# A change to a kernel

A Trainium2 kernel in raw Bass. Each change is traced through the code before it is run; then its result is given, and at the end why.

## The inputs

From the reference program:

~~~python
kernel_name = 'mk_decoder_postln_d1_seqx_r8_3e6045'
~~~

The reference program's inputs, by name, type and shape:

~~~text
x: float32 [4, 256, 256]
itok_BxS_13_99985: int32 [4, 256]
ctx_2048: float32 [4, 256, 256]
L0_attn_Win: float32 [12320, 256]
L0_attn_Wout: float32 [256, 2048]
L0_attn_A_log: float32 [32]
L0_attn_dt_bias: float32 [32]
L0_attn_conv_w_x: float32 [32, 64, 4]
L0_attn_conv_w_b: float32 [32, 128, 4]
L0_attn_conv_w_c: float32 [32, 128, 4]
L0_ffn_gate_w: float32 [16, 256]
L0_ffn_w_gate: float32 [16, 176, 256]
L0_ffn_w_up: float32 [16, 176, 256]
L0_ffn_w_down: float32 [16, 256, 176]
L0_ffn_sw_gate: float32 [176, 256]
L0_ffn_sw_up: float32 [176, 256]
L0_ffn_sw_down: float32 [256, 176]
L0_ffn_expert_bias: float32 [16]
~~~

## The kernel

This version passes the check below. Parts that the changes do not touch are left out, as marked.

~~~python
import concourse.bass as bass
from concourse import mybir
from contextlib import ExitStack
F32 = mybir.dt.float32
F32R = mybir.dt.float32r
BF16 = mybir.dt.bfloat16
I32 = mybir.dt.int32
ALU = mybir.AluOpType
ACT = mybir.ActivationFunctionType
AX = mybir.AxisListType
P = 128
NB, T, D = 4, 256, 256
NT = NB * T
TB = NT // P
KD = D // P
H, HP, N, TAPS = 32, 64, 128, 4
NPAIR = H // 2
# ... lines 18 to 21 left out
TAPS_OF = [[(slice(h, h + 1), s) for h in (0, 1) for s in (1, 2, 3)] if m == 0 else
           [(slice(0, 2), 1), (slice(0, 2), 2), (slice(0, 1), 3), (slice(1, 2), 3)] for m in range(NCONV)]
# ... lines 24 to 27 left out
EX = 4
VOCAB = 12500
TPE = VOCAB // EX
NE, FF = 16, 176
FH = FF // 2
ME = NE + 1
GW = 2 * FF
RW = KD * GW + 2 * D
PICKS = 2
NBLK = (PICKS * NT - NE) // P + NE
TBS = (NT - EX) // P + EX
NPR = (TBS + 1) // 2
ITEMS = TBS + NBLK
RES = D + 4
EARLY = 8
# ... lines 43 to 48 stand in the diff
LN_EPS = 1e-5
RMS_EPS = 1e-6
def build_layer(nc, xT, x, winT, wdtT, a_log, dt_bias, woutT, ids, ctxT, gateT, ebias, wsh, wgu, wdn, out):
    x1_dram = nc.dram_tensor("x1_scratch", (NT, D), F32, kind="Internal").ap()
    x2_dram = nc.dram_tensor("x2_scratch", (TBS * P, D), F32, kind="Internal").ap()
    res_dram = nc.dram_tensor("res_scratch", (TBS * P, RES), F32, kind="Internal").ap()
    ys_dram = nc.dram_tensor("ys_scratch", (NBLK * P, D), F32, kind="Internal").ap()
    cum_dram = nc.dram_tensor("cum_scratch", (H, NT), F32, kind="Internal").ap()
    with ExitStack() as ctx:
        def sb(name, shape, dt=F32):
            return ctx.enter_context(nc.sbuf_tensor(name, shape, dt))
        def sem(name):
# ... lines 61 to 69 stand in the diff
        cum_b = sb("cum_b", [P, 2, 2, NT])
        dt_tok = sb("dt_tok", [P, TB, H])
        cum_tok = sb("cum_tok", [P, TB, H])
        ident = sb("ident", [P, P])
# ... lines 74 to 82 left out
        ln_v = sb("ln_v", [P, 2, 2])
        with ExitStack() as mixer:
            x_hi, x_lo, w_hi, w_lo, decay, y_hi, y_lo = (mixer.enter_context(nc.sbuf_tensor(name, shape, dt)) for name, shape, dt in
                                             (("x_hi", [P, KD, NT], F32R), ("x_lo", [P, KD, NT], F32R),
# ... lines 87 to 94 stand in the diff
        u_tok = sb("u_tok", [P, 2, FF])
        h_T = sb("h_T", [FH, 2, 2, P])
        y_blk = sb("y_blk", [P, NW, D])
        xT_raw = y_all[:, 0:2, :]
        wdt = y_all[:, 2, 0:KD * H].rearrange("p (k h) -> p k h", k=KD)
        dt_e, dt_l, dt_ch, dt_da, dt_cum = (y_all[0:H, 3 + i, :] for i in range(5))
        conv_f = conv[:, :, :, :].rearrange("p a b t -> p (a b t)")
        at = [0]
# ... lines 103 to 118 stand in the diff
        w_sh = w_raw[:, :, :].rearrange("p r w -> p (r w)")[:, 0:RW]
        row = [0]
        def take(n):
            row[0] += n
            return y_all[:, 11:16, :].rearrange("p a t -> p (a t)")[:, row[0] - n:row[0]]
# ... lines 124 to 129 left out
        logit, ew, rank, pos = (take(TBS * NE).rearrange("p (b e) -> p b e", b=TBS) for _ in range(4))
        mine = [take(TBS * NE).rearrange("p (b e) -> p b e", b=TBS) for _ in range(PICKS)]
        cum, over = (take(NE * TBS) for _ in range(2))
        n_blk, cum_blk, first_blk = (take(NE) for _ in range(3))
        lmax, slot_sum = (take(TBS) for _ in range(2))
        meta = take(TBS * 4).rearrange("p (b c) -> p b c", b=TBS)
        slot, slot_r, slot_j = (take(PICKS * TBS).bitcast(I32) for _ in range(3))
# ... lines 137 to 141 left out
        in_blk = take(PICKS * TBS * NBLK)
        in_blk_pb = take(PICKS * TBS * NBLK).bitcast(BF16).rearrange("p (s c j) -> p s c j", c=2, j=NBLK)
        slot_t = take(PICKS * TB).bitcast(I32)
        e_pick, w_pick = (take(PICKS * TB).rearrange("p (k b) -> p k b", k=PICKS) for _ in range(2))
        lsum, lrec = (take(TB) for _ in range(2))
        at2 = [0]
        def take_c(n):
            at2[0] += n
# ... lines 150 to 155 stand in the diff
        goes_on_x = take_c(EX * TB)
        b_of_x = take_c(TB * TBS)
        ids_tok = take_c(TB).bitcast(I32)
        own_x, rank_x, pos_x, cut_x = (take_c(TB * EX).rearrange("p (b e) -> p b e", b=TB) for _ in range(4))
        cum_x, over_x = (take_c(EX * TB) for _ in range(2))
        n_blk_x, cum_blk_x, first_blk_x = (take_c(EX) for _ in range(3))
        slot_x, slot_rx, slot_jx = (take_c(TB).bitcast(I32) for _ in range(3))
        blk_le_x = take_c(TBS * EX).rearrange("p (j e) -> p j e", j=TBS)
        blk_nx = take_c(TBS)
        blk_ex, tok_x = (take_c(TBS).bitcast(I32) for _ in range(2))
        tab_x = take_c(3 * TBS)
        in_x = take_c(TB * TBS)
        in_x_pb = take_c(TB * 3 * TBS // 2).bitcast(BF16).rearrange("p (s c j) -> p s c j", c=3, j=TBS)
        is_x = take_c(TB * P // 2).bitcast(BF16).rearrange("p (k t) -> p k t", t=P)
        valid, no_slot = (take_c(TBS) for _ in range(2))
        var_e, minus_h, root, root_a, root_b = (take_c(EARLY) for _ in range(5))
        ln_m2 = take_c(TBS * 2).rearrange("p (j c) -> p j c", j=TBS)
        ln_v2 = take_c(2 * TBS).rearrange("p (c j) -> p c j", c=2)
        ln_r = xs[:, 0:4, :].rearrange("p (r a) d -> p r (a d)", r=2)
        names = ("ld_x ld_c z_const st_cum d_x d_dt a_dt s_dt s_dtT d_dtT "
                 "w_split u_done p_arg p_lo s_done xt_done y_done ms_done "
                 "a_copy a_z a_silu a_decay a_sq a_ln a_rs "
# ... lines 178 to 194 stand in the diff
                e.wait_ge(s, value)
        def steps(e, step, after_first=None):
            step(0, 0, True, False, False)
            if after_first:
                after_first()
            step(1, 1, True, True, False)
            with e.Fori(0, (NPAIR - 2) // 2) as k:
                step(k * 2 + 2, 0, True, True, True)
                step(k * 2 + 3, 1, True, True, True)
            step(NPAIR, 0, False, True, True)
            step(NPAIR + 1, 1, False, False, True)
        def half_read(n, f):
# ... lines 207 to 209 left out
            return S["v_tap"], n * TAP_N + TAP_AT[m] + 1 + [
                i for i, (on, s) in enumerate(TAPS_OF[m]) if s == TAPS - 1 and on.start == h][0]
        def normed(j):
            if j < EARLY:
                return S["n1p"], j + 1
            return S["n1"], j + 1 - EARLY
# ... lines 216 to 224 left out
        def _(sp):
# ... lines 226 to 232 left out
            def load_cum(n, par):
                row = cum_dram[bass.ds(2 * n, 2), :].rearrange("(o h) t -> o h t", o=1)
                sp.dma_start(cum_b[:, par, :, :], row.broadcast_to([P, 2, NT])).then_inc(ld_cum[par], 16)
# ... lines 236 to 242 left out
            with sp.Fori(0, (NPAIR - 2) // 2) as k:
# ... lines 244 to 249 left out
            sp.wait_ge(S["u_done"], NPAIR * 2 * NTILE)
            sp.dma_start(wo_sb[:, :, :], woutT.rearrange("(i p) d -> p i d", p=P)).then_inc(S["ld_wo"], 16)
            def load_down(hf):
                n = NE * 2 * D // 2
                sp.dma_start(w_dn[:, hf * n:(hf + 1) * n], wdn[:, hf * n:(hf + 1) * n]).then_inc(S["ld_dn"], 16)
            sp.wait_ge(S["p_arg"], NPAIR * 3 * NB)
            sp.dma_start(ids_tok, ids).then_inc(S["ld_id"], 16)
            sp.wait_ge(S["v_m"], NPAIR * UNITS)
            sp.wait_ge(S["s_done"], NPAIR * UNITS)
# ... lines 259 to 278 stand in the diff
                sp.dma_start(w_gu[:, c * n_gu:(c + 1) * n_gu], wgu[:, c * n_gu:(c + 1) * n_gu]
                             ).then_inc(S["ld_gu"], 16)
            for j in range(TBS):
                sp.wait_ge(*normed(j))
                sp.dma_start(x2_dram[j * P:(j + 1) * P, :], xg[:, j, :]).then_inc(S["st_x2"], 16)
            for j in range(TBS):
                sp.wait_ge(S["p_res"], j + 1)
                sp.dma_start(res_dram[j * P:(j + 1) * P, 0:D], xg[:, j, :]).then_inc(S["st_res"], 16)
            sp.wait_ge(S["v_meta"], 2)
            sp.dma_start(res_dram[:, D:RES].rearrange("(j p) c -> p j c", p=P), meta[:, :, :]).then_inc(S["st_res"], 16)
# ... lines 289 to 293 left out
            for b in range(TB):
                sp.wait_ge(S["n2"], b + 1)
                sp.dma_start(out[b * P:(b + 1) * P, :], o_tok[:, b, :]).then_inc(S["st_out"], 16)
            sp.wait_ge(S["st_out"], 16 * TB)
        @block.gpsimd
        def _(pool):
# ... lines 300 to 305 left out
            link(pool.memset(ident[:, :], 0.0))
# ... lines 307 to 318 left out
            def split(n, par):
# ... lines 320 to 323 left out
                pool.tensor_tensor(w_hi[:, par, :], raw, zero[:, :].broadcast_to([P, KD * PW]), ALU.add).then_inc(S["w_split"], 1)
# ... lines 325 to 327 left out
            def log_decay(q, qp, b):
# ... lines 329 to 332 left out
                for j, (c, t) in enumerate(((0, T), (T, SC))):
                    pool.tensor_tensor(decay[:, 2 * b:2 * b + 2, c:t],
                                       cum_b[:, qp, :, b * T + j * P:(b + 1) * T],
                                       cum_tok[:, 2 * b + j, bass.ds(q * 2, 2)].unsqueeze(2)
                                       .broadcast_to([P, 2, t - c]), ALU.subtract).then_inc(S["p_arg"], 1)
                ge(pool, S["p_arg"], q * 12 + 3 * b + 2)
                diag = decay[:, 2 * b:2 * b + 2, :].rearrange("p h (j t) -> p h j t", t=P)[:, :, 0:3:2, :]
                pool.tensor_tensor(diag, diag, mask[:, :].unsqueeze(1).unsqueeze(1).broadcast_to([P, 2, 2, P]),
                                   ALU.add).then_inc(S["p_arg"], 1)
            def norm(p, pp, g):
# ... lines 343 to 346 left out
                pool.tensor_tensor(dst, z_gate[:, pp, h], y_rs[:, g, :], ALU.mult).then_inc(S["v_y"], 1)
            def low_part(p, g):
                ge(pool, S["a_sq"], 2 * (p * 2 + g + 1))
                pool.tensor_tensor(y_lo[:, :], y_sq[:, :], y_hi[:, :].bitcast(F32), ALU.subtract).then_inc(S["p_lo"], 1)
# ... lines 351 to 375 left out
            with pool.Fori(0, (NPAIR - 4) // 2) as k:
                step(k * 2 + 2, 0, True, True, True, True)
                step(k * 2 + 3, 1, True, True, True, True)
            step(NPAIR - 2, 0, True, True, True, True)
            step(NPAIR - 1, 1, False, True, True, True)
            step(NPAIR, 0, False, True, True, False)
            step(NPAIR + 1, 1, False, False, True, False)
            pool.wait_ge(S["p_arg"], NPAIR * 3 * NB)
# ... lines 384 to 398 left out
                            allow_small_or_imprecise_dtypes=True))
            clink(pool.iota(b_of_x, pattern=[[1, TB], [0, TBS]], base=0, channel_multiplier=0,
                            allow_small_or_imprecise_dtypes=True))
            clink(pool.iota(b_of, pattern=[[0, PICKS], [1, TBS], [0, NBLK]], base=0, channel_multiplier=0,
# ... lines 403 to 408 stand in the diff
                               ).then_inc(S["p_xpb"], 1)
            pool.tensor_tensor(in_x_pb[:, :, 1, :], ix, b_of_x.rearrange("p (s j) -> p s j", j=TBS), ALU.mult
                               ).then_inc(S["p_xpb"], 1)
            pool.tensor_tensor(in_x_pb[:, :, 2, :], ix, ix, ALU.mult).then_inc(S["p_xpb"], 1)
            pool.wait_ge(S["v_xtok"], 1)
            pool.wait_ge(S["st_x1"], 16 * TB)
# ... lines 415 to 422 stand in the diff
                rk[0] += 1
                ins.then_inc(S["p_root"], 1)
                pool.wait_ge(S["p_root"], rk[0])
            for c in range(2):
                g = slice(c * EARLY // 2, (c + 1) * EARLY // 2)
                pool.wait_ge(S["v_root"], c + 1)
                root_link(pool.tensor_scalar(minus_h[:, g], var_e[:, g], -0.5, None, ALU.mult))
                for _ in range(3):
                    root_link(pool.tensor_tensor(root_a[:, g], minus_h[:, g], root[:, g], ALU.mult))
                    root_link(pool.tensor_tensor(root_b[:, g], root_a[:, g], root[:, g], ALU.mult))
                    root_link(pool.tensor_scalar(root_a[:, g], root_b[:, g], 1.5, None, ALU.add))
                    root_link(pool.tensor_tensor(root[:, g], root_a[:, g], root[:, g], ALU.mult))
                for j in range(g.start, g.stop):
                    pool.tensor_scalar(xg[:, j, :], xg[:, j, :], ln_m2[:, j, 0:1], root[:, j:j + 1],
                                       ALU.subtract, ALU.mult).then_inc(S["n1p"], 1)
# ... lines 438 to 440 left out
                                   ).then_inc(S["p_h"], 1)
            def gather_block(j):
                if j >= NX:
# ... lines 444 to 450 stand in the diff
                    pool.wait_ge(S["gu_done"], TBS)
                pool.indirect_dma_start(res_tok[:, b, :], None, res_dram,
                                        bass.IndirectOffsetOnAxis(ap=slot_x[:, b:b + 1], axis=0)
                                        ).then_inc(S["ld_res"], 16)
            def add_residual(i):
# ... lines 456 to 458 left out
                pool.tensor_tensor(xg[:, i, :], xg[:, i, :], y_blk[:, i % NW, :], ALU.add).then_inc(S["p_res"], 1)
# ... lines 460 to 470 left out
            for j in range(NX):
# ... lines 472 to 476 left out
            for j in range(NX, NBLK):
# ... lines 478 to 483 left out
            for b in range(TB):
                for k in range(PICKS):
                    pool.indirect_dma_start(y_of[:, k, b, :], None, ys_dram,
# ... lines 487 to 489 left out
        def _(pe):
            pe.wait_ge(S["ld_x"], 16)
            pe.wait_ge(S["ld_c"], 48)
            for hf in range(2):
                for k in range(KD):
                    mm = pe.matmul(ps[0:H, 4 + hf, :], wdt[:, k, :], xT_raw[:, k, hf * 512:(hf + 1) * 512],
                                   start=(k == 0), stop=(k == KD - 1))
            mm.then_inc(S["s_dt"], 1)
            def turn_dt():
                pe.wait_ge(S["d_dt"], 3)
                pe.wait_ge(S["z_const"], 10)
                for i, src in enumerate((dt_l, dt_cum)):
                    for b in range(TB):
                        mm = pe.transpose(ps[:, 4 + i, b * H:(b + 1) * H], src[:, b * P:(b + 1) * P],
                                          ident[0:H, 0:H])
                mm.then_inc(S["s_dtT"], 1)
                pe.wait_ge(S["d_dtT"], 1)
            def out_project(b, first, end):
                if first == 0:
# ... lines 509 to 520 stand in the diff
                    ge(pe, S["a_silu"], q * NCONV + 1)
                    ge(pe, S["v_m"], q * UNITS - 1 + c)
                    for b in range(4):
                        mm = pe.transpose(ps[:, 4 + c, b * P:(b + 1) * P],
                                          conv[:, qp, 0, (4 * c + b) * P:(4 * c + b + 1) * P], ident[:, :])
                    mm.then_inc(S["xt_done"], 1)
                def project(j):
# ... lines 528 to 533 left out
                    for kk in range(KD):
                        w = slice(kk * PW + tile * P, kk * PW + tile * P + P)
                        t = slice(hf * 512, hf * 512 + 512)
                        for wp, xp in ((w_hi, x_hi), (w_hi, x_lo), (w_lo, x_hi)):
                            mm = pe.matmul(ps[:, j % 4, :], wp[:, par, w], xp[:, kk, t],
                                           start=(i == 0), stop=(i == 5))
                            i += 1
                    mm.then_inc(S["u_done"], 1)
# ... lines 542 to 553 left out
                def mix(p, b):
# ... lines 555 to 559 left out
                    for j, (c, t) in enumerate(((0, T), (T, SC))):
                        for h in range(2):
                            ch = slice(h * HP, (h + 1) * HP)
                            mm = pe.matmul(ps[ch, 6 + g, (b % 2) * T + j * P:(b % 2) * T + T], xs[:, 2 * b + j, ch],
                                           decay[:, 2 * b + h, c:t], start=(j == 0), stop=(j == 1),
                                           skip_group_check=True)
                            if j == 1:
                                mm.then_inc(S["y_done"], 1)
# ... lines 568 to 577 left out
                for j in range(2 * NTILE):
                    if front:
                        project(j)
                    if tail and j == 1:
# ... lines 582 to 584 left out
                        if isinstance(n, int) and n == NPAIR + 1:
                            pe.wait_ge(S["a_z"], 2 * NPAIR)
                            out_project(0, 0, NPAIR - 1)
# ... lines 588 to 601 left out
            def ranks_by_id():
                pe.wait_ge(S["p_const"], 4)
                pe.wait_ge(S["v_own"], 1)
                pe.matmul(ps[:, 2, 0:TB * EX].rearrange("p (b e) -> p b e", b=TB), before_w, own_x, start=True, stop=True)
                pe.matmul(ps[:, 3, 0:EX * TB].rearrange("p (e b) -> p e b", e=EX), ones_w,
                          own_x.rearrange("p b e -> p e b"), start=True, stop=True).then_inc(S["s_xrank"], 1)
            def table_by_id():
                pe.wait_ge(S["p_xpb"], 3)
                pe.wait_ge(S["v_xis"], 2)
                for b in range(TB):
                    mm = pe.matmul(ps[:, 2, 0:3 * TBS].rearrange("p (c j) -> p c j", c=3), is_x[:, b, :],
# ... lines 613 to 626 stand in the diff
            def read_ctx(j):
                n = min(4, TBS - j)
                _, got = nc.values_load_multi_w_load_instructions(
                    blk_ex[0:1, j:j + n], engines=[mybir.EngineType.PE], min_val=0, max_val=EX - 1)
# ... lines 631 to 637 stand in the diff
                    mm = pe.transpose(ps[:, 2 + j % 2, k * P:(k + 1) * P], xg[:, j, k * P:(k + 1) * P], ident[:, :])
                mm.then_inc(S["xt1"], 1)
            def ctx_hidden(j):
                pe.wait_ge(S["a_xg"], j + 1)
                if j >= 2:
                    pe.wait_ge(S["v_gx"], j - 1)
                for k in range(KD):
                    mm = pe.matmul(ps[:, 4 + j % 2, 0:D], xgT[:, j % 2, k, :],
                                   ctx_w[:, bass.ds(ctx_of[j], 1), k, :].rearrange("p a w -> p (a w)"),
                                   start=(k == 0), stop=(k == KD - 1))
                mm.then_inc(S["hx_done"], 1)
            def turn_g(j):
                pe.wait_ge(S["v_gx"], j + 1)
                if j >= 2:
                    pe.wait_ge(S["a_gx"], j - 1)
                for k in range(KD):
                    mm = pe.transpose(ps[:, 6 + j % 2, k * P:(k + 1) * P], g_tok[:, j % 2, k * P:(k + 1) * P], ident[:, :])
                mm.then_inc(S["gt_done"], 1)
            def ctx_down(j):
                pe.wait_ge(S["a_gx"], j + 1)
                if j >= 2:
                    pe.wait_ge(S["r1"], j - 1)
                else:
                    pe.wait_ge(S["r0"], TB)
                for k in range(KD):
                    mm = pe.matmul(ps[:, j % 2, 0:D], gT[:, j % 2, k, :],
                                   ctx_w[:, bass.ds(ctx_of[j], 1), k, :].rearrange("p a w -> p (a w)"),
                                   start=(k == 0), stop=(k == KD - 1))
                mm.then_inc(S["o1"], 1)
            def x2_blocks(q):
                return range(2 * q, min(2 * q + 2, TBS))
            def turn_x2(q):
                if q == 0:
                    pe.wait_ge(S["a_xg"], TBS)
                elif q == 2:
                    pe.wait_ge(S["a_gx"], TBS)
                else:
                    pe.wait_ge(S["a_t1"], q if q == 1 else q - 1)
                for j in x2_blocks(q):
                    pe.wait_ge(*normed(j))
                    for k in range(KD):
                        mm = pe.transpose(ps[:, x2_bank(q), k * D + (j % 2) * P:k * D + (j % 2 + 1) * P],
                                          xg[:, j, k * P:(k + 1) * P], ident[:, :])
                mm.then_inc(S["t1"], 1)
            def router(q):
                pe.wait_ge(S["a_t1"], q + 1)
                if q == 0:
                    pe.wait_ge(S["ld_rt"], 32)
                for j in x2_blocks(q):
                    for k in range(KD):
                        mm = pe.matmul(logits_of(j, j + 1), x2T[:, k, j * P:(j + 1) * P], gate_w[:, k, :],
                                       start=(k == 0), stop=(k == KD - 1))
                    mm.then_inc(S["lg_done"], 1)
            def ranks():
                pe.wait_ge(S["p_const"], 11)
                pe.wait_ge(S["v_taken"], 2)
                pe.wait_ge(S["a_t1"], NPR)
# ... lines 695 to 699 left out
            def slot_table():
                pe.wait_ge(S["p_pb"], 1)
                pe.wait_ge(S["a_pb"], 1)
                for k in range(PICKS * TBS):
                    if k % 4 == 0:
                        pe.wait_ge(S["v_is"], k // 4 + 1)
                    mm = pe.matmul(ps[:, 2, 0:2 * NBLK].rearrange("p (c j) -> p c j", c=2), slot_is[:, k, :],
                                   in_blk_pb[:, k, :, :], start=(k == 0), stop=(k == PICKS * TBS - 1))
# ... lines 708 to 714 stand in the diff
                    pe.wait_ge(S["v_tab"], 1)
                for k in range(KD):
                    mm = pe.transpose(ps[:, 2 + i % 2, k * P:(k + 1) * P], xb[:, j % NX, k * P:(k + 1) * P], ident[:, :])
                mm.then_inc(S["tx_done"], 1)
            def gate_up(i):
                if i < 2:
                    pe.wait_ge(S["v_gx"], TBS - 1 + i)
# ... lines 722 to 725 left out
                if i < TBS:
                    pe.wait_ge(S["ld_sh"], 16)
                    pe.wait_ge(S["a_t1"], i // 2 + 1)
                    xt, w = x2T[:, :, i * P:(i + 1) * P], w_sh
                    for k in range(KD):
                        mm = pe.matmul(ps[:, gu_bank(i), 0:GW], xt[:, k, :], w[:, k * GW:(k + 1) * GW],
                                       start=(k == 0), stop=(k == KD - 1))
                else:
# ... lines 734 to 737 left out
                    for k in range(KD):
                        mm = pe.matmul(ps[:, gu_bank(i), 0:GW], xbT[:, i % 2, k, :],
                                       gu_of[:, bass.ds(expert_of[j], 1), k, :].rearrange("p a w -> p (a w)"),
                                       start=(k == 0), stop=(k == KD - 1))
                mm.then_inc(S["gu_done"], 1)
            def turn_hidden(i):
# ... lines 744 to 747 left out
                if i < 2:
                    pe.wait_ge(S["r1"], TBS)
# ... lines 750 to 753 left out
                for c in range(2):
                    mm = pe.transpose(ps[0:FH, i % 2, c * P:(c + 1) * P], h_tok[:, i % 2, c * FH:(c + 1) * FH], ident[:, :])
                mm.then_inc(S["ht_done"], 1)
            def down(i):
# ... lines 758 to 765 left out
                elif i == 0:
                    pe.wait_ge(S["a_t1"], NPR)
                else:
                    pe.wait_ge(S["a_lg"], 2)
                for c in range(2):
                    if i < TBS:
                        mm = pe.matmul(ps[:, 6 + i % 2, 0:D], h_T[:, i % 2, c, :],
                                       w_sh[0:FH, KD * GW + c * D:KD * GW + (c + 1) * D], start=(c == 0), stop=(c == 1))
                    else:
                        mm = pe.matmul(ps[:, 6 + i % 2, 0:D], h_T[:, i % 2, c, :],
                                       dn_of[:, bass.ds(expert_of[i - TBS], 1), c, :].rearrange("p a w -> p (a w)"),
                                       start=(c == 0), stop=(c == 1))
                mm.then_inc(S["dn_done"], 1)
# ... lines 779 to 781 left out
            def read_experts(j):
                n = min(4, NBLK - j)
                _, got = nc.values_load_multi_w_load_instructions(
# ... lines 785 to 787 left out
            pe.wait_ge(S["ld_ctx"], 16)
# ... lines 789 to 851 left out
        def _(act):
# ... lines 853 to 858 left out
            act.activation(w_hi[:, 0, :], w_raw[:, 0, 0:KD * PW], ACT.Copy).then_inc(S["w_split"], 1)
# ... lines 860 to 872 left out
            def step(n, par, front, mid, tail):
# ... lines 874 to 920 left out
                if mid:
                    for b, j in enumerate((1, 2, 7, 8)):
# ... lines 923 to 936 left out
            def layer_norm_scale(b, i):
                act.wait_ge(S[f"s{i}"], b + 1)
                act.activation(ln_v[:, b % 2, 0:1], ln_m[:, b % 2, 1:2], ACT.Ln, bias=eps_ln[:, 0:1]
                               ).then_inc(S[f"l{i}"], 1)
# ... lines 941 to 948 stand in the diff
                if j >= 2:
                    act.wait_ge(S["hx_done"], j - 1)
                act.activation(xgT[:, j % 2, :, :], ps[:, 2 + j % 2, 0:D].rearrange("p (k t) -> p k t", k=KD), ACT.Copy
                               ).then_inc(S["a_xg"], 1)
            def silu_ctx(j):
                act.wait_ge(S["hx_done"], j + 1)
                if j >= 2:
                    act.wait_ge(S["gt_done"], j - 1)
                act.activation(g_tok[:, j % 2, :], ps[:, 4 + j % 2, 0:D], ACT.Silu).then_inc(S["a_sx"], 1)
            def take_g(j):
                act.wait_ge(S["gt_done"], j + 1)
                if j >= 2:
                    act.wait_ge(S["o1"], j - 1)
                act.activation(gT[:, j % 2, :, :], ps[:, 6 + j % 2, 0:D].rearrange("p (k t) -> p k t", k=KD), ACT.Copy
                               ).then_inc(S["a_gx"], 1)
            def take_x2(q):
                act.wait_ge(S["t1"], q + 1)
                w = min(2, TBS - 2 * q) * P
                act.activation(x2T[:, :, 2 * q * P:2 * q * P + w],
                               ps[:, x2_bank(q), :].rearrange("p (k t) -> p k t", k=KD)[:, :, 0:w], ACT.Copy
                               ).then_inc(S["a_t1"], 1)
            def take_logits(lo, hi):
                act.wait_ge(S["lg_done"], hi)
                act.activation(logit[:, lo:hi, :], logits_of(lo, hi).rearrange("p (b e) -> p b e", b=hi - lo), ACT.Copy
                               ).then_inc(S["a_lg"], 1)
            def lanes_in_block():
                act.wait_ge(S["v_in"], 1)
                act.activation(in_blk_pb[:, :, 0, :], in_blk.rearrange("p (s j) -> p s j", j=NBLK), ACT.Copy,
# ... lines 977 to 984 left out
            def silu_gate(i):
# ... lines 986 to 989 left out
                if i < TBS:
# ... lines 991 to 993 left out
                    act.activation(u_tok[:, i % 2, :], ps[:, gu_bank(i), FF:GW], ACT.Copy).then_inc(S["a_u"], 1)
# ... lines 995 to 1000 left out
            def take_y(i):
# ... lines 1002 to 1013 left out
                act.activation(dst, ps[:, 6 + i % 2, 0:D], ACT.Copy).then_inc(S["a_y"], 1)
# ... lines 1015 to 1030 left out
            act.wait_ge(S["s1"], TBS)
            act.activation(ln_v2[:, 0, EARLY:TBS], ln_m2[:, EARLY:TBS, 1], ACT.Ln, bias=eps_ln[:, 0:1]).then_inc(S["l1"], 1)
            act.wait_ge(S["l1"], 1)
            act.activation(ln_v2[:, 1, EARLY:TBS], ln_v2[:, 0, EARLY:TBS], ACT.Exp, scale=-0.5).then_inc(S["q1"], 1)
# ... lines 1035 to 1065 left out
            act.activation(e_pick, res_tok[:, :, D + 2:D + 4].rearrange("p b k -> p k b"), ACT.Exp).then_inc(S["a_el"], 1)
# ... lines 1067 to 1069 left out
        def _(dve):
# ... lines 1071 to 1073 left out
            dve.tensor_tensor(x_lo[:, :, :], xT_raw, x_hi[:, :, :].bitcast(F32), ALU.subtract).then_inc(S["d_x"], 1)
# ... lines 1075 to 1096 left out
            def step(n, par, front, mid, tail):
# ... lines 1098 to 1110 left out
                def tap(m, i):
# ... lines 1112 to 1122 left out
                    dve.scalar_tensor_tensor(out=o[:, :, s:], in0=u[:, :, 0:T - s],
                                             scalar=w_raw[:, par, c:c + 1], in1=o[:, :, s:],
                                             op0=ALU.mult, op1=ALU.add).then_inc(S["v_tap"], 1)
# ... lines 1126 to 1150 left out
                    weigh(7)
            steps(dve, step, take_dt)
            def ln_front(b, i):
                r = ln_r[:, b % 2, :]
# ... lines 1155 to 1162 stand in the diff
                                             op0=ALU.mult, op1=ALU.add).then_inc(S["v_mix"], 1)
                    dve.wait_ge(S["v_mix"], b + 1)
                    dve.scalar_tensor_tensor(out=r, in0=y_of[:, 1, b, :], scalar=w_pick[:, 1, b:b + 1], in1=r,
                                             op0=ALU.mult, op1=ALU.add).then_inc(S["r2"], 1)
                dve.wait_ge(S[f"r{i}"], b + 1)
                stat(dve.bn_stats(ln_s[:, b % 2, :], r))
                dve.bn_aggr(ln_m[:, b % 2, :], ln_s[:, b % 2, :]).then_inc(S[f"s{i}"], 1)
            def ln_back(b, i, dst):
                dve.wait_ge(S[f"q{i}"], b + 1)
                dve.wait_ge(S[f"s{i}"], b + 1)
                dve.tensor_scalar(dst, ln_r[:, b % 2, :], ln_m[:, b % 2, 0:1], ln_v[:, b % 2, 1:2],
                                  ALU.subtract, ALU.mult).then_inc(S[f"n{i}"], 1)
# ... lines 1175 to 1190 left out
            def places(link, own, B, E, go, of_e, in_block, cum, over, n_blk, cum_blk, first, rank, pos):
# ... lines 1192 to 1209 left out
            def owners_by_id():
                dve.wait_ge(S["ld_id"], 16)
                xlink(dve.tensor_scalar(own_x[:, :, 0], ids_tok, float(TPE), None, ALU.is_lt),
                      dve.tensor_scalar(cut_x[:, :, 1], ids_tok, float(TPE), None, ALU.is_ge),
                      dve.tensor_scalar(cut_x[:, :, 2], ids_tok, float(2 * TPE), None, ALU.is_ge),
                      dve.tensor_scalar(own_x[:, :, 3], ids_tok, float(3 * TPE), None, ALU.is_ge))
                xlink(dve.tensor_tensor(own_x[:, :, 1], cut_x[:, :, 1], cut_x[:, :, 2], ALU.subtract))
                dve.tensor_tensor(own_x[:, :, 2], cut_x[:, :, 2], own_x[:, :, 3], ALU.subtract).then_inc(S["v_own"], 1)
                dve.wait_ge(S["v_own"], 1)
            def slots_by_id():
                dve.wait_ge(S["p_const"], 8)
                dve.wait_ge(S["s_xrank"], 1)
                places(xlink, own_x, TB, EX, goes_on_x, ps[:, 3, 0:EX * TB],
                       ps[:, 2, 0:TB * EX].rearrange("p (b e) -> p b e", b=TB),
# ... lines 1224 to 1235 left out
                experts_of_blocks(xlink, TBS, EX, blk_le_x, cum_blk_x, blk_nx)
                dve.tensor_scalar(blk_ex, blk_nx, float(EX - 1), None, ALU.min).then_inc(S["v_xeid"], 1)
            def tokens_by_id():
                dve.wait_ge(S["s_xtab"], 1)
                xlink(dve.tensor_copy(tab_x, ps[:, 2, 0:3 * TBS]))
                dve.scalar_tensor_tensor(out=tok_x, in0=tab_x[:, TBS:2 * TBS], scalar=float(P), in1=tab_x[:, 0:TBS],
                                         op0=ALU.mult, op1=ALU.add).then_inc(S["v_xtok"], 1)
                dve.tensor_copy(valid, tab_x[:, 2 * TBS:3 * TBS]).then_inc(S["v_valid"], 1)
# ... lines 1244 to 1260 stand in the diff
            def sum_ctx(j):
                dve.wait_ge(S["o1"], j + 1)
                dve.tensor_tensor(xg[:, j, :], ps[:, j % 2, 0:D], xg[:, j, :], ALU.add).then_inc(S["r1"], 1)
                dve.wait_ge(S["r1"], j + 1)
                stat(dve.bn_stats(ln_s[:, j % 2, :], xg[:, j, :]))
                dve.bn_aggr(ln_m2[:, j, :], ln_s[:, j % 2, :]).then_inc(S["s1"], 1)
            def first_roots(c):
                g = slice(c * EARLY // 2, (c + 1) * EARLY // 2)
                dve.wait_ge(S["s1"], g.stop)
                dve.tensor_scalar(var_e[:, g], ln_m2[:, g, 1], LN_EPS, None, ALU.add).then_inc(S["v_ve"], 1)
                dve.wait_ge(S["v_ve"], c + 1)
                dve.tensor_scalar(root[:, g].bitcast(I32), var_e[:, g].bitcast(I32), -0.5, RSQRT_GUESS, ALU.mult, ALU.add
                                  ).then_inc(S["v_root"], 1)
# ... lines 1274 to 1280 left out
            dve.wait_ge(S["s1"], TBS)
            dve.wait_ge(S["q1"], 1)
            for j in range(EARLY, TBS):
                dve.tensor_scalar(xg[:, j, :], xg[:, j, :], ln_m2[:, j, 0:1], ln_v2[:, 1, j:j + 1],
                                  ALU.subtract, ALU.mult).then_inc(S["n1"], 1)
# ... lines 1286 to 1288 left out
            for c, (lo, hi) in enumerate(((0, EARLY), (EARLY, TBS))):
# ... lines 1290 to 1327 left out
            dve.scalar_tensor_tensor(out=tok_of, in0=tok_pb[:, NBLK:2 * NBLK], scalar=float(P), in1=tok_pb[:, 0:NBLK],
                                     op0=ALU.mult, op1=ALU.add).then_inc(S["v_tab"], 1)
# ... lines 1330 to 1335 left out
            for k in range(PICKS):
                dve.tensor_reduce(meta[:, :, 2 + k], mine[k], AX.X, ALU.add).then_inc(S["v_meta"], 1)
# ... lines 1338 to 1345 left out
            for i in range(TBS, ITEMS + 1):
# ... lines 1347 to 1350 left out
                if i == ITEMS - 2:
                    dve.wait_ge(S["ld_res"], 16 * TB)
                    dve.tensor_copy(slot_t.rearrange("p (k b) -> p k b", k=PICKS),
                                    res_tok[:, :, D:D + 2].rearrange("p b k -> p k b")).then_inc(S["v_slot"], 1)
# ... lines 1355 to 1409 left out
~~~

## The check

Each version is built for the chip and then run in the instruction-level simulator with its race detector on. The run must end, and the outputs must be finite and agree with the reference within bounds. A version can fail by a data race, a semaphore race, a deadlock, NaN or inf, wrong values, a read of memory that it has not written, or a refusal by the build. The simulator fills memory that was never written with NaN and refuses most reads of bytes that still belong to an earlier tile.

## Change 1, to the kernel above

~~~diff
--- before.py
+++ after.py
@@ -43,6 +43,9 @@
 NX = 8
 RSQRT_GUESS = float(0x5f3759df)
 NW = 4
+HALF = NT // 2
+YRING = 4
+ORDER = (0, 1, 4, 5, 6, 7, 2, 3)
 NEG = -1.0e30
 PAD = -3.0e38
 HIT = 3.0e38
@@ -61,9 +64,13 @@
             return ctx.enter_context(nc.semaphore(name))
         ps = ctx.enter_context(nc.psum_tensor("ps", [P, 8, 512], F32))
         w_raw = sb("w_raw", [P, 2, RAWW])
+        def shadow(name, shape, at):
+            return nc.alloc_sbuf_tensor_at(name, shape, F32R, offset=at)
+        conv_at = -(-nc.sbuf_base // 32) * 32
         conv = sb("conv", [P, 2, NCONV, NT])
         z_gate = sb("z_gate", [P, 2, NT])
         xs = sb("xs", [P, TB, P])
+        y_at = -(-nc.sbuf_base // 32) * 32
         y_all = sb("y_all", [P, NPAIR, NT])
         y_sq = sb("y_sq", [P, 512])
         y_rs = y_all[:, NPAIR - 1, :].rearrange("p (g t) -> p g t", g=2)
@@ -87,8 +94,13 @@
                                               ("w_hi", [P, 2, KD * PW], F32R), ("w_lo", [P, 2, KD * PW], F32R),
                                               ("decay", [P, UNITS, SC], F32), ("y_hi", [P, 512], F32R),
                                               ("y_lo", [P, 512], F32R)))
+        late_at = -(-nc.sbuf_base // 32) * 32
         late = sb("late", [P, 2, NPAIR * D])
         wo_sb = late[:, 0, :].rearrange("p (i d) -> p i d", i=NPAIR)
+        wo_hi = shadow("wo_hi", [P, NPAIR, D], late_at + 4 * NPAIR * D)
+        wo_lo = shadow("wo_lo", [P, NPAIR, D], conv_at + 4 * YRING * HALF)
+        y_high = shadow("y_high", [P, YRING, HALF], conv_at)
+        y_low = shadow("y_low", [P, NPAIR, NT], y_at)
         xb = sb("xb", [P, NX, D])
         xbT = sb("xbT", [P, 2, KD, P])
         h_tok = sb("h_tok", [P, 2, FF])
@@ -103,16 +115,17 @@
         def carve(n):
             at[0] += n
             return conv_f[:, at[0] - n:at[0]]
+        xg = carve(TBS * D).rearrange("p (j d) -> p j d", j=TBS)
+        xgT, gT = (carve(2 * KD * P).rearrange("p (r k t) -> p r k t", r=2, k=KD) for _ in range(2))
+        slot_is = conv_f[:, at[0]:at[0] + PICKS * TBS * P // 2].bitcast(BF16).rearrange("p (k t) -> p k t", t=P)
+        ctx_w = carve(EX * KD * D).rearrange("p (e k f) -> p e k f", e=EX, k=KD)
+        at[0] = LATE = YRING * HALF + NPAIR * D
         x_tok = carve(TB * D).rearrange("p (b d) -> p b d", b=TB)
         x1 = carve(TB * D).rearrange("p (b d) -> p b d", b=TB)
-        ctx_w = carve(EX * KD * D).rearrange("p (e k f) -> p e k f", e=EX, k=KD)
-        xg = carve(TBS * D).rearrange("p (j d) -> p j d", j=TBS)
-        xgT, gT = (carve(2 * KD * P).rearrange("p (r k t) -> p r k t", r=2, k=KD) for _ in range(2))
-        x2T = conv_f[:, 0:KD * TBS * P].rearrange("p (k t) -> p k t", k=KD)
-        res_tok = conv_f[:, 0:TB * RES].rearrange("p (b r) -> p b r", b=TB)
-        o_tok = conv_f[:, TB * RES:TB * (RES + D)].rearrange("p (b d) -> p b d", b=TB)
-        y_of = conv_f[:, TB * (RES + D):TB * (RES + D) + PICKS * TB * D].rearrange("p (k b d) -> p k b d", k=PICKS, b=TB)
-        slot_is = conv_f[:, 2 * TB * D:2 * TB * D + PICKS * TBS * P // 2].bitcast(BF16).rearrange("p (k t) -> p k t", t=P)
+        x2T = conv_f[:, LATE:LATE + KD * TBS * P].rearrange("p (k t) -> p k t", k=KD)
+        res_tok = conv_f[:, LATE:LATE + TB * RES].rearrange("p (b r) -> p b r", b=TB)
+        y_of = conv_f[:, 0:PICKS * TB * D].rearrange("p (k b d) -> p k b d", k=PICKS, b=TB)
+        o_tok = conv_f[:, PICKS * TB * D:LATE].rearrange("p (b d) -> p b d", b=TB)
         g_tok = z_gate[:, 0, 0:2 * D].rearrange("p (r f) -> p r f", r=2)
         w_gu = y_all[:, 0:11, :].rearrange("p a t -> p (a t)")
         w_dn = late[0:FH, :, :].rearrange("p a t -> p (a t)")
@@ -150,6 +163,7 @@
             return cum_b[:, :, :, :].rearrange("p a b t -> p (a b t)")[:, at2[0] - n:at2[0]]
         before_w, ones_w, lane = (take_c(P) for _ in range(3))
         lane_p = take_c(1)
+        o_turned = take_c(KD * HALF).rearrange("p (c t) -> p c t", c=KD)
         step128 = take_c(TBS)
         b_of = take_c(PICKS * TBS * NBLK)
         goes_on = take_c(NE * TBS)
@@ -178,17 +192,16 @@
                  "v_tap v_xs v_m v_yz v_y "
                  "ld_wo ld_xt ld_ctx ld_id ld_rt ln_st o0 r0 s0 l0 q0 n0 r2 s2 l2 q2 n2 "
                  "p_const v_own s_xrank v_xr v_xin p_xpb v_xis s_xtab v_xtok v_xeid v_valid st_x1 "
-                 "v_ve v_root p_root xt1 a_xg hx_done a_sx v_gx gt_done a_gx o1 r1 s1 l1 q1 n1 n1p t1 a_t1 "
+                 "a_wo v_wo a_yh v_yl p_yl yh_done oh_done a_oh v_ve v_root p_root xt1 a_xg hx_done a_sx v_gx gt_done a_gx o1 r1 s1 l1 q1 n1 n1p t1 a_t1 "
                  "lg_done a_lg v_rt v_taken s_rank v_in a_pb p_pb v_is s_tab v_tab v_eid v_meta p_pad "
                  "ld_sh ld_gu ld_dn st_x2 st_res ld_res v_slot a_el "
                  "tx_done a_xt gu_done a_s a_u p_h v_h ht_done a_ht v_ht dn_done a_y p_res v_mix st_out")
         S = {n: sem(n) for n in names.split()}
         ld_w = [sem("ld_w0"), sem("ld_w1")]
         ld_cum = [sem("ld_cum0"), sem("ld_cum1")]
-        ld_xb = [sem(f"ld_xb{i}") for i in range(NX)]
         st_y = [sem(f"st_y{i}") for i in range(NW)]
         ld_y = [sem(f"ld_y{b}") for b in range(TB)]
-        ld_xg = [sem(f"ld_xg{j}") for j in range(TBS)]
+        ld_row = [sem(f"ld_row{j}") for j in range(max(TBS, NX))]
         block = ctx.enter_context(nc.Block())
         def ge(e, s, value):
             if not (isinstance(value, int) and value <= 0):
@@ -259,20 +272,22 @@
             sp.wait_ge(S["v_xs"], 2 * NPAIR)
             sp.wait_ge(S["xt_done"], 2 * NPAIR)
             sp.dma_start(x_tok, x.rearrange("(b p) d -> p b d", p=P)).then_inc(S["ld_xt"], 16)
-            sp.dma_start(ctx_w, ctxT.rearrange("e (k p) f -> p e k f", p=P)).then_inc(S["ld_ctx"], 16)
             sp.wait_ge(S["v_tap"], NPAIR * TAP_N)
             sp.wait_ge(S["w_split"], 2 * NPAIR)
             sp.dma_start(w_sh, wsh).then_inc(S["ld_sh"], 16)
-            load_down(1)
-            for b in range(TB):
-                sp.wait_ge(S["n0"], b + 1)
+            for pos, b in enumerate(ORDER):
+                if pos == 2:
+                    sp.wait_ge(S["yh_done"], NPAIR)
+                    sp.dma_start(ctx_w, ctxT.rearrange("e (k p) f -> p e k f", p=P)).then_inc(S["ld_ctx"], 16)
+                    load_down(1)
+                sp.wait_ge(S["n0"], pos + 1)
                 sp.dma_start(x1_dram[b * P:(b + 1) * P, :], x1[:, b, :]).then_inc(S["st_x1"], 16)
-            sp.wait_ge(S["o0"], TB)
+            sp.wait_ge(S["o0"], 4)
             sp.dma_start(gate_w, gateT.rearrange("(k p) e -> p k e", p=P)).then_inc(S["ld_rt"], 16)
             sp.dma_start(eb_sb, ebias.rearrange("(o e) -> o e", o=1).broadcast_to([P, NE])
                          ).then_inc(S["ld_rt"], 16)
             for j in range(TBS):
-                sp.wait_ge(ld_xg[j], 16)
+                sp.wait_ge(ld_row[j], 16)
             load_down(0)
             n_gu = NE * KD * GW // 4
             for c in range(4):
@@ -403,6 +418,11 @@
                             allow_small_or_imprecise_dtypes=True))
             clink(pool.memset(goes_on, 1.0))
             clink(pool.memset(goes_on.rearrange("p (e b) -> p e b", b=TBS)[:, :, 0:1], 0.0))
+            for i in range(YRING, NPAIR):
+                pool.wait_ge(S["a_yh"], i + 1)
+                t = slice(HALF, NT)
+                pool.tensor_tensor(y_low[:, i, t], y_all[:, i, t], y_high[:, i % YRING, :].bitcast(F32), ALU.subtract
+                                   ).then_inc(S["p_yl"], 1)
             pool.wait_ge(S["v_xin"], 1)
             ix = in_x.rearrange("p (s j) -> p s j", j=TBS)
             pool.tensor_tensor(in_x_pb[:, :, 0, :], ix, lane_p.unsqueeze(2).broadcast_to([P, TB, TBS]), ALU.mult
@@ -415,8 +435,8 @@
             for j in range(TBS):
                 pool.indirect_dma_start(xg[:, j, :], None, x1_dram,
                                         bass.IndirectOffsetOnAxis(ap=tok_x[:, j:j + 1], axis=0)
-                                        ).then_inc(ld_xg[j], 16)
-            pool.wait_ge(S["o0"], TB)
+                                        ).then_inc(ld_row[j], 16)
+            pool.wait_ge(S["o0"], 4)
             pool.memset(biased[:, :, NE:NBI], PAD).then_inc(S["p_pad"], 1)
             rk = [0]
             def root_link(ins):
@@ -444,7 +464,7 @@
                     pool.wait_ge(S["tx_done"], j - NX + 1)
                 pool.indirect_dma_start(xb[:, j % NX, :], None, x2_dram,
                                         bass.IndirectOffsetOnAxis(ap=tok_of[:, j:j + 1], axis=0)
-                                        ).then_inc(ld_xb[j % NX], 16)
+                                        ).then_inc(ld_row[j % NX], 16)
             def gather_res(b):
                 if b == 0:
                     pool.wait_ge(S["st_res"], 16 * (TBS + 1))
@@ -509,12 +529,36 @@
                     pe.wait_ge(S["ld_wo"], 16)
                     pe.wait_ge(S["v_y"], 2 * NPAIR - 2)
                 if end == NPAIR:
-                    pe.wait_ge(S["v_y"], 2 * NPAIR - 1 + b // 4)
+                    pe.wait_ge(S["v_y"], 2 * NPAIR - 1)
                 for i in range(first, end):
                     mm = pe.matmul(ps[:, b % 2, 0:D], y_all[:, i, b * P:(b + 1) * P], wo_sb[:, i, :],
                                    start=(i == 0), stop=(i == NPAIR - 1))
                 if end == NPAIR:
                     mm.then_inc(S["o0"], 1)
+            def project_half():
+                for i in range(NPAIR):
+                    if i % 4 == 0:
+                        pe.wait_ge(S["v_wo"], i // 4 + 1)
+                    if i < YRING:
+                        pe.wait_ge(S["v_yl"], i + 1)
+                    else:
+                        pe.wait_ge(S["p_yl"], i + 1 - YRING)
+                    for c in range(KD):
+                        d = slice(c * P, (c + 1) * P)
+                        for k, (w, y) in enumerate(((wo_hi, y_high[:, i % YRING, :]), (wo_lo, y_high[:, i % YRING, :]),
+                                                    (wo_hi, y_low[:, i, HALF:NT]))):
+                            mm = pe.matmul(ps[:, 4 + c, :], w[:, i, d], y, start=(i == 0 and k == 0),
+                                           stop=(i == NPAIR - 1 and k == 2))
+                    mm.then_inc(S["yh_done"], 1)
+            def turn_half():
+                for c in range(KD):
+                    pe.wait_ge(S["a_oh"], c + 1)
+                for j in range(2):
+                    for b in (2 * j, 2 * j + 1):
+                        for c in range(KD):
+                            mm = pe.transpose(ps[:, 6 + j, (b % 2) * D + c * P:(b % 2) * D + (c + 1) * P],
+                                              o_turned[:, c, b * P:(b + 1) * P], ident[:, :])
+                    mm.then_inc(S["oh_done"], 1)
             def step(n, par, front, mid, tail):
                 q, qp, r = n - 1, 1 - par, n - 2
                 def x_to_tokens(c):
@@ -613,14 +657,17 @@
                                    in_x_pb[:, b, :, :], start=(b == 0), stop=(b == TB - 1))
                 mm.then_inc(S["s_xtab"], 1)
             out_project(1, 0, NPAIR - 1)
-            for b in range(TB):
-                if b >= 2:
-                    ge(pe, S["r0"], b - 1)
-                out_project(b, NPAIR - 1 if b < 2 else 0, NPAIR)
-                if b == 2:
-                    ranks_by_id()
-                if b == 6:
-                    table_by_id()
+            out_project(0, NPAIR - 1, NPAIR)
+            out_project(1, NPAIR - 1, NPAIR)
+            ranks_by_id()
+            project_half()
+            pe.wait_ge(S["r0"], 1)
+            out_project(2, 0, NPAIR // 2)
+            table_by_id()
+            turn_half()
+            out_project(2, NPAIR // 2, NPAIR)
+            pe.wait_ge(S["r0"], 2)
+            out_project(3, 0, NPAIR)
             for _ in range(11):
                 pe.matmul(ps[:, 7, 0:3 * P], ident[:, :], cum_b[:, 0, 0, 0:3 * P], start=True, stop=True)
             ctx_of = {}
@@ -631,7 +678,7 @@
                 for q, v in enumerate(got):
                     ctx_of[j + q] = v
             def turn_x1(j):
-                pe.wait_ge(ld_xg[j], 16)
+                pe.wait_ge(ld_row[j], 16)
                 if j >= 2:
                     pe.wait_ge(S["a_xg"], j - 1)
                 for k in range(KD):
@@ -708,7 +755,7 @@
                 mm.then_inc(S["s_tab"], 1)
             def turn_block(i):
                 j = i - TBS
-                pe.wait_ge(ld_xb[j % NX], 16 * (j // NX + 1))
+                pe.wait_ge(ld_row[j % NX], 16 + 16 * (j // NX + 1))
                 if j >= 2:
                     pe.wait_ge(S["a_xt"], j - 1)
                 else:
@@ -941,8 +988,26 @@
                 act.wait_ge(S[f"l{i}"], b + 1)
                 act.activation(ln_v[:, b % 2, 1:2], ln_v[:, b % 2, 0:1], ACT.Exp, scale=-0.5
                                ).then_inc(S[f"q{i}"], 1)
-            for b in range(TB):
-                layer_norm_scale(b, 0)
+            def high_y(i):
+                act.wait_ge(S["v_y"], 2 * i + 2)
+                if i >= YRING:
+                    act.wait_ge(S["yh_done"], i - YRING + 1)
+                act.activation(y_high[:, i % YRING, :], y_all[:, i, HALF:NT], ACT.Copy).then_inc(S["a_yh"], 1)
+            act.wait_ge(S["ld_wo"], 16)
+            for c in range(4):
+                part = slice(4 * c, 4 * c + 4)
+                act.activation(wo_hi[:, part, :], wo_sb[:, part, :], ACT.Copy).then_inc(S["a_wo"], 1)
+            for i in range(YRING):
+                high_y(i)
+            layer_norm_scale(0, 0)
+            layer_norm_scale(1, 0)
+            for i in range(YRING, NPAIR):
+                high_y(i)
+            act.wait_ge(S["yh_done"], NPAIR)
+            for c in range(KD):
+                act.activation(o_turned[:, c, :], ps[:, 4 + c, :], ACT.Copy).then_inc(S["a_oh"], 1)
+            for pos in range(2, TB):
+                layer_norm_scale(pos, 0)
             act.preload_act_table_set("silu_and_others")
             def take_x1(j):
                 act.wait_ge(S["xt1"], j + 1)
@@ -1155,8 +1220,13 @@
                 if b >= 2:
                     dve.wait_ge(S[f"n{i}"], b - 1)
                 if i == 0:
-                    dve.wait_ge(S["o0"], b + 1)
-                    dve.tensor_tensor(r, ps[:, b % 2, 0:D], x_tok[:, b, :], ALU.add).then_inc(S["r0"], 1)
+                    if 2 <= b < 6:
+                        dve.wait_ge(S["oh_done"], b // 2)
+                        src = ps[:, 5 + b // 2, (b % 2) * D:(b % 2 + 1) * D]
+                    else:
+                        dve.wait_ge(S["o0"], b + 1 if b < 2 else b - 3)
+                        src = ps[:, b % 2, 0:D]
+                    dve.tensor_tensor(r, src, x_tok[:, ORDER[b], :], ALU.add).then_inc(S["r0"], 1)
                 else:
                     dve.wait_ge(ld_y[b], 16 * PICKS)
                     dve.scalar_tensor_tensor(out=r, in0=y_of[:, 0, b, :], scalar=w_pick[:, 0, b:b + 1], in1=res_tok[:, b, 0:D],
@@ -1244,17 +1314,26 @@
                 dve.tensor_scalar(no_slot, tab_x[:, 2 * TBS:3 * TBS], -float(NBLK * P), float(NBLK * P), ALU.mult, ALU.add
                                   ).then_inc(S["v_valid"], 1)
             dve.wait_ge(S["ld_xt"], 16)
-            for b in range(TB):
-                ln_front(b, 0)
-                if b >= 1:
-                    ln_back(b - 1, 0, x1[:, b - 1, :])
-                if b == 1:
-                    owners_by_id()
-                if b == 3:
+            owners_by_id()
+            for c in range(4):
+                dve.wait_ge(S["a_wo"], c + 1)
+                part = slice(4 * c, 4 * c + 4)
+                dve.tensor_tensor(wo_lo[:, part, :], wo_sb[:, part, :], wo_hi[:, part, :].bitcast(F32), ALU.subtract
+                                  ).then_inc(S["v_wo"], 1)
+            for i in range(YRING):
+                dve.wait_ge(S["a_yh"], i + 1)
+                t = slice(HALF, NT)
+                dve.tensor_tensor(y_low[:, i, t], y_all[:, i, t], y_high[:, i, :].bitcast(F32), ALU.subtract
+                                  ).then_inc(S["v_yl"], 1)
+            for n in range(TB):
+                ln_front(n, 0)
+                if n == 1 or n >= 3:
+                    ln_back(n - 1, 0, x1[:, ORDER[n - 1], :])
+                if n == 1:
+                    ln_back(1, 0, x1[:, ORDER[1], :])
                     slots_by_id()
-                if b == 6:
                     tokens_by_id()
-            ln_back(TB - 1, 0, x1[:, TB - 1, :])
+            ln_back(TB - 1, 0, x1[:, ORDER[TB - 1], :])
             def gate_ctx(j):
                 dve.wait_ge(S["a_sx"], j + 1)
                 dve.tensor_tensor(g_tok[:, j % 2, :], g_tok[:, j % 2, :], ps[:, 4 + j % 2, 0:D], ALU.mult).then_inc(S["v_gx"], 1)
~~~

### Trace

1. The diff, in order.
   - Constants: HALF=512, YRING=4, ORDER.
   - F32R aliases: y_high and wo_lo over `conv`, wo_hi over `late`'s second half, y_low over y_all.
   - `conv` is recarved (xg, xgT, gT, slot_is, ctx_w, x_tok, x1, x2T, res_tok, y_of, o_tok). o_turned is added in cum_b.
   - Semaphores: a_wo, v_wo, a_yh, v_yl, p_yl, yh_done, oh_done, a_oh are new; ld_row replaces ld_xb and ld_xg.
   - SP: ctx_w and load_down(1) move behind yh_done, x1 stores follow ORDER, and the o0 wait becomes 4.
   - Pool: y_low for i=4..15, and the o0 wait becomes 4.
   - PE: project_half (banks 4, 5), turn_half (banks 6, 7), a new sequence of out_project, new ld_row counts.
   - ACT: wo_hi, y_high, o_turned. DVE: wo_lo, y_low for i=0..3, a reordered LayerNorm loop.

2. Carve sizes in floats. xg takes 11*256=2816, and xgT with gT ends at 3840. slot_is is 3840..5248 and ctx_w 3840..5888. LATE = 2048+4096 = 6144, so x_tok is 6144..8192 and x1 8192..10240. The old carve ended at 9984, and `conv` is a multiple of 2048 floats, so it holds at least 10240. y_of is 0..4096 and o_tok 4096..6144, exactly 2048. The listed cum_b pieces, with o_turned's 1024, end at 3582 of 4096. These fit.

3. Can the aliases hit live bytes? wo_hi lies on old w_hi and w_lo bytes. ACT waits ld_wo, which SP issues after `u_done` reaches NPAIR*2*NTILE, so PE has finished reading the weights. y_high is written by ACT after its own steps and `v_y`; the tail of those steps is partly left out, but v_y follows the mixing that consumed the masked scores and token copies. x_tok is loaded after v_m, s_done, v_xs and xt_done. ctx_w (inside wo_lo) and load_down(1) (over wo_hi) wait `yh_done` 16. No overlap is shown.

4. Ring of y_high. i=0: ACT writes slot 0, a_yh=1; DVE makes y_low[0], v_yl=1; PE multiplies, yh_done=1. i=4: ACT waits yh_done 1, which already follows DVE's read of slot 0; Pool waits a_yh 5 and gives p_yl 1, which PE awaits as `i + 1 - YRING`. i=15: ACT waits yh_done 12, Pool gives p_yl 12, PE waits 12. The counts agree. y_low overwrites y_all in place only after ACT read that row, and out_project reads only columns below 512. The hi/lo products match the passing pattern of three F32R matmuls.

5. Can the new order lock? DVE does owners, wo_lo, four y_low, then ln_front(0), which needs o0=1; PE gives it with no new DVE dependency. ACT does scales 0 and 1 after s0=1 and 2, both reachable. DVE at n=1 runs ln_back 0 and 1, then slots_by_id, which needs s_xrank from PE before project_half. tokens_by_id needs s_xtab; PE reaches table_by_id after project_half and r0>=1, while Pool finishes p_yl and then takes v_xin. ACT drains banks 4 and 5 after yh_done 16, and a_oh 1, 2 open turn_half. n=2: n0>=1 holds. n=3: n0>=2 holds, followed by ln_back(2). n=7: n0>=6 holds. No cycle appears.

6. Block mapping. pos 2,3 wait oh_done 1 and read bank 5+1=6, blocks 4 and 5; pos 4,5 wait oh_done 2 and read bank 7, blocks 6 and 7. pos 6 waits o0 3 and reads bank 0 (block 2); pos 7 waits o0 4 and reads bank 1 (block 3). ORDER gives the same blocks, so the indices are right.

7. Who may overwrite each bank before DVE reads it? Bank 0 for block 2 waits `r0` 1 and bank 1 for block 3 waits `r0` 2: closed. Banks 2 and 3 are reused by table_by_id after v_xis. Banks 4 and 5 are next written by ctx_hidden, behind a_xg, which ACT gives after its a_oh copies. Banks 6 and 7 remain.

8. PE's next write to bank 7 after turn_half is in the unchanged loop: `pe.matmul(ps[:, 7, 0:3 * P], ident[:, :], cum_b[:, 0, 0, 0:3 * P], start=True, stop=True)`, run 11 times. It sits directly behind `out_project(3, 0, NPAIR)`. Is DVE's read of `ps[:, 7, 0:256]` (pos 4) and `ps[:, 7, 256:512]` (pos 5) ordered before it? From turn_half's second `oh_done` on, PE runs out_project(2, 8, 16), whose only wait is `v_y` 31; then `pe.wait_ge(S["r0"], 2)`; then out_project(3, 0, 16), whose first==0 waits are on ld_wo and v_y. DVE's reads of bank 7 produce r0 = 5 and 6. The highest r0 PE has asked for is 2, and table_by_id's v_xis wait lies before turn_half. Nothing from DVE's pos 4 or 5 reaches PE.

9. Could another engine carry that order? ACT's a_oh precedes oh_done. Pool's p_xpb precedes turn_half as well. The hunk around out_project(3) and the loop is contiguous, so no wait hides between them. Write columns 0..383 overlap pos 4's columns wholly and pos 5's in half. The Trainium skill's PSUM page says a TensorE write and a VectorE read in one bank and quadrant at the same time raise a collision, without arbitration. Before the change bank 7 held no pending LayerNorm input here, so the filler matmuls were harmless; now they overwrite a live bank.

10. The timing also makes contact plausible: DVE must go through pos 2 and 3 with their waits on ACT's Ln and Exp before pos 4, while PE has only 24 matmuls before the filler. Even if DVE were earlier, the accesses stay unordered.

11. ld_row: rows 0..7 receive 16 from the xg gather, then xb adds 16 each time; `16 + 16 * (j // NX + 1)` gives 32 at j=0 and 80 at j=30 (j//8=3). Consistent. The first wait of turn_x1 is 16, and the xb gathers depend on later work.

12. Weighing: aliases, ring, order and counts close. The unordered pair on PSUM bank 7, filler matmul against the DVE reads for blocks 6 and 7, exists on every schedule. Wrong values could follow, but the race detector should report the pair first. The forecast is a data race.

Verdict before the run: it fails with a data race (chance of passing: 5 in 100).

### Result

The version failed with a data race.

~~~text
PsumBankConflict: PSUM bank conflict (core 0): PE WRITE(ps) and the earlier DVE READ(ps) both use PSUM bank 7, partitions 0-31, and nothing orders them: the earlier instruction is DVE instruction #611 and engine PE is only synchronized with DVE instructions through #592.
Prior Instruction I-6109 : DVE TensorTensor wait:S[oh_done]>=2 out=[dt.float32@xs_set+256:[[1024, 128], [1, 256]]] in=[dt.float32@ps_set+3840:[[4096, 128], [1, 256]], dt.float32@conv_set+7936:[[10240, 128], [1, 256]]] op=AluOpType.add  update:S[r0]++1
Current Instruction I-2183 :  PE Matmult out=[dt.float32@ps_set+3584:[[4096, 128], [1, 384]]] in=[dt.float32@cum_b_set:[[4096, 128], [1, 384]], dt.float32@ident_set:[[128, 128], [1, 128]]] start_tensor_calc=True stop_tensor_calc=True tile_size=(128, 128) tile_position=(0, 0) 
~~~

## Trying a fix

Steps 8 and 9 found this fault. DVE #611, which waits `oh_done` 2 and reads from ps+3840, is pos 5; PE's writer at ps+3584 is the filler, synchronized only through #592. The repair must keep the filler off unread banks. Bank 4 is free: `turn_half` already waits for both `a_oh` counts, so no further wait is needed.

~~~diff
--- before.py
+++ after.py
@@ -670,5 +670,5 @@
             out_project(3, 0, NPAIR)
             for _ in range(11):
-                pe.matmul(ps[:, 7, 0:3 * P], ident[:, :], cum_b[:, 0, 0, 0:3 * P], start=True, stop=True)
+                pe.matmul(ps[:, 4, 0:3 * P], ident[:, :], cum_b[:, 0, 0, 0:3 * P], start=True, stop=True)
             ctx_of = {}
             def read_ctx(j):
~~~

ACT's copy of bank 4 is awaited through `a_oh` before the filler, and `ctx_hidden(0)` later overwrites that bank in PE order with `start` set. `turn_g` reaches banks 6 and 7 only after `v_gx`, which DVE gives after its whole LayerNorm loop. No count or space changes. The remaining risk is a fault that the first message hid, in the new aliases, in the counts, or in left-out lines of the PE sequence. Chance of passing: 84 in 100.

The patched version passed the check.

The pass confirms that bank 4 is free for the filler and that the race is gone, in the simulator only, since the patched version was not run on a chip. The patch cures the fault with no added wait: the filler still follows `out_project(3, 0, NPAIR)` directly, so it may overlap DVE's reads of bank 7. Nothing of the change is given up, and the printed lines show no second place to mend.

## Why change 1 failed

The rule is that a TensorE write and a VectorE read must not meet in one PSUM bank and quadrant; it comes from the message and the Trainium skill's PSUM page. Before change 1 DVE's layer-norm input lay in `ps[:, b % 2, 0:D]`, banks 0 and 1, so the fillers in bank 7 met no pending read. Change 1 puts the input for blocks 6 and 7 in bank 7, and no wait of PE before the fillers covers DVE's reads of it. A chip is exposed too: colliding readers can get wrong data, and an early filler overwrites columns 0 to 383 that DVE still needs.

The trace in hindsight. The forecast was right, and step 8 decided it: the last `r0` that PE awaits is 2. Position 4 has the same gap, not run separately; moving the filler to bank 4 closes both.
Step 7 is false in "Banks 2 and 3 are reused by table_by_id": its matmuls write only `ps[:, 2, ...]`.
Step 10 is false in "pos 2 and 3 with their waits on ACT's Ln and Exp before pos 4": `ln_front(4)` needs `n0` 3, so only position 2's scale is awaited; `ln_back(3)` comes after it.
The pass of the patched version settles, for the simulator, the doubts about aliases, ring, deadlock and `ld_row` counts. Step 3 partly rested on left-out lines.

To carry over. When a change moves live results into a PSUM bank that later matmuls write, fillers included, check that the write is ordered after the last read, by a wait on the reader's semaphore or through another engine, counting the values in the new order. A filler can instead be given a bank whose last reader is already awaited.
